# A change to a kernel

A Trainium2 kernel in raw Bass. Each change is traced through the code before it is run; then its result is given, and at the end why.

## The inputs

From the reference program:

~~~python
kernel_name = 'mk_decoder_preln_d1_seqx_r4_682b52'
~~~

The reference program's inputs, by name, type and shape:

~~~text
x: float32 [8, 512, 256]
ctx_1024: float32 [8, 64, 256]
mask_BxSxS2_if1: int32 [8, 512, 64]
L0_attn_w_qkv: float32 [768, 256]
L0_attn_w_out: float32 [256, 256]
L0_xattn_Wq: float32 [256, 256]
L0_xattn_bq: float32 [256]
L0_xattn_Wk: float32 [256, 256]
L0_xattn_bk: float32 [256]
L0_xattn_Wv: float32 [256, 256]
L0_xattn_bv: float32 [256]
L0_xattn_Wo: float32 [256, 256]
L0_xattn_bo: float32 [256]
L0_ffn_Wqkv: float32 [768, 256]
L0_ffn_bqkv: float32 [768]
L0_ffn_Wo: float32 [256, 256]
L0_ffn_bo: float32 [256]
L0_ffn_g1: float32 [256]
L0_ffn_be1: float32 [256]
L0_ffn_g2: float32 [256]
L0_ffn_be2: float32 [256]
L0_ffn_Wg: float32 [8, 256]
L0_ffn_W1: float32 [8, 256, 1024]
L0_ffn_b1: float32 [8, 1024]
L0_ffn_W2: float32 [8, 1024, 256]
L0_ffn_b2: float32 [8, 256]
~~~

## The kernel

This version passes the check below. Parts that the changes do not touch are left out, as marked.

~~~python
from contextlib import ExitStack
from itertools import islice
import concourse.bass as bass
from concourse import mybir
F32 = mybir.dt.float32
BF16 = mybir.dt.bfloat16
I32 = mybir.dt.int32
U32 = mybir.dt.uint32
ALU = mybir.AluOpType
ACT = mybir.ActivationFunctionType
AX = mybir.AxisListType
P = 128
B, S, D = 8, 512, 256
KD = D // P
TILES = S // P
# ... lines 16 to 34 left out
        self.sem = ctx.enter_context(nc.semaphore(name))
        self.per, self.ahead = per, ahead
    def count(self, n, k):
        return n * self.per + (k + self.ahead)
# ... lines 39 to 61 left out
CROSS_FILLS = ["s3", "oT0", "oT1", "out0", "out1", "xT2_0", "xT2_1", "q2_0", "q2_1", "shiftT2", "out2_0", "out2_1"]
FRONT_FILLS = ["xT0", "xT1", "q0", "k0", "q1", "k1"]
FILLS = ["s3", "oT0", "oT1", "out0", "out1", "v0", "v1", "xT2_0", "xT2_1", "q2_0", "q2_1", "vg", "shiftT", "ctxT",
# ... lines 65 to 67 left out
CROSS_MAX, WINDOW_MAX = 2 * TILES, 30
EARLY_MAX = 4
EARLY_BEFORE_S2 = min(EARLY_MAX, 1)
SCORE_MAX = CROSS_MAX + WINDOW_MAX
BEFORE_S3, BEFORE_HEADS, BEFORE_OUT0, BEFORE_OUT1, BEFORE_V0, BEFORE_V1, BEFORE_Q0, BEFORE_Q1, BEFORE_VG = 6, 8, 10, 12, 14, 16, 18, 20, 22
CROSS_EXP, WINDOW_EXP = PAIRS, 9 * GROUPS
CROSS_SUMS, WINDOW_SUMS = KD, GROUPS
# ... lines 75 to 78 left out
def attention_program(nc, t, mem, later_loads):
    ctx = ExitStack()
    with ctx:
        def sb(name, shape, dt=F32):
            return ctx.enter_context(nc.sbuf_tensor(name, shape, dt))
        def signal(name, per, ahead=0):
            return Signal(ctx, nc, name, per, ahead)
        def cross_signal(name, per, ahead=0):
            return Signal(ctx, nc, name, per, ahead - per)
        identf = sb("identf", [P, P])
        ident = sb("ident", [P, P], BF16)
# ... lines 90 to 94 left out
        w_qkv = sb("w_qkv", [P, KD, 3 * D])
# ... lines 96 to 118 left out
        xT = sb("xT", [P, KD, S])
# ... lines 120 to 125 left out
        top = sb("top", [P, TILES, HEADS])
        top_prefix = sb("top_prefix", [P, 2, HEADS])
        top2 = sb("top2", [P, TILES, HEADS])
        shift = sb("shift", [P, TILES, P], BF16)
        shiftT = sb("shiftT", [P, S], BF16)
        shift2, shiftT2 = shift, shiftT
        probs = sb("probs", [P, 2, GROUP_COLS])
        rden = sb("rden", [P, S])
# ... lines 134 to 137 left out
        oT = sb("oT", [P, KD, S])
# ... lines 139 to 153 left out
        ps_max = mem["ps_a"]
        ps_exp = mem["ps_b"]
        ps_out = mem["ps_c"]
        ps_work = mem["ps_d"]
        first_loaded = signal("first_loaded", 0)
        consts_loaded = signal("consts_loaded", 0)
        consts_set = signal("consts_set", 0)
# ... lines 161 to 175 left out
        work_full = signal("work_full", len(FILLS), len(FRONT_FILLS) - len(CROSS_FILLS))
        xT_ready = signal("xT_ready", KD)
# ... lines 178 to 184 left out
        v_ready = signal("v_ready", 2)
        vprefix_ready = signal("vprefix_ready", 1)
        max_full = signal("max_full", SCORE_MAX, EARLY_MAX - CROSS_MAX)
        max_free = signal("max_free", SCORE_MAX, 2 + EARLY_MAX - CROSS_MAX)
        top_joined = signal("top_joined", 1)
        shift_hi = signal("shift_hi", 1)
        shift_ready = signal("shift_ready", 1)
        shiftT_ready = signal("shiftT_ready", 1)
# ... lines 193 to 196 left out
        exp_full = signal("exp_full", CROSS_EXP + WINDOW_EXP, -CROSS_EXP)
        exp_done = signal("exp_done", CROSS_EXP + WINDOW_EXP, 2 - CROSS_EXP)
        probs_cut = signal("probs_cut", 2 * HEADS)
        probs_used = signal("probs_used", CROSS_SUMS + WINDOW_SUMS, 2 - CROSS_SUMS)
# ... lines 201 to 266 left out
        def work_claim(pe, n, name):
            order, j = work_place(n, name)
            if j >= 2:
                pe.wait_ge(*released(n, order[j - 2]))
            elif order is FIRST_FILLS:
                pe.wait_ge(*released(-1, FRONT_FILLS[j - 2]))
            elif order is not FRONT_FILLS:
                pe.wait_ge(*released(n - 1, FILLS[j - 2]))
            return ps_work[:, j % 2, :]
        def work_take(eng, n, name):
            order, j = work_place(n, name)
            if order is FRONT_FILLS:
                filled = j + 1
            elif order is FIRST_FILLS:
                filled = len(FRONT_FILLS) + j + 1
            elif order is CROSS_FILLS:
                filled = work_full.count(n, j + 1 - len(FRONT_FILLS))
            else:
                filled = work_full.count(n, j + 1)
            eng.wait_ge(work_full.sem, filled)
            return ps_work[:, j % 2, :]
        with nc.Block() as block:
# ... lines 289 to 529 left out
                def shift_parts(n, tops, out, hi, ready):
                    nc.vector.tensor_scalar(out[:, :, 0:HEADS], tops[:, :, :], -1.0, None,
                                            ALU.mult).then_inc(hi.sem, 1)
                    dve.wait_ge(hi.sem, hi.count(n, 1))
                    nc.vector.scalar_tensor_tensor(out[:, :, HEADS:2 * HEADS], tops[:, :, :], -1.0,
                                                   out[:, :, 0:HEADS], ALU.mult, ALU.subtract
                                                   ).then_inc(ready.sem, 1)
# ... lines 537 to 671 left out
                def exps(n, user, fills):
                    for f, (lo, width) in fills:
                        act.wait_ge(exp_full.sem, exp_full.count(n, f + 1))
                        nc.scalar.activation(probs[:, user % 2, lo:lo + width], ps_exp[:, f % 2, 0:width],
                                             ACT.Exp).then_inc(exp_done.sem, 1)
# ... lines 677 to 686 left out
                def values(n, i):
                    copy_out(n, f"v{i}", v_ready, lambda ps: [
                        (v_ones[:, 2 * i:2 * i + 2, :, 0:HD], ps.rearrange("p (c h w) -> p c h w", c=2, w=HD))])
# ... lines 690 to 787 left out
            def _(pe):
# ... lines 789 to 803 left out
                def values(n, i):
                    ps = work_claim(pe, n, f"v{i}")
                    for c in (2 * i, 2 * i + 1):
                        for k in range(KD):
                            mm = nc.tensor.matmul(ps[:, (c % 2) * D:(c % 2 + 1) * D], xT[:, k, c * P:(c + 1) * P],
                                                  w_qkv[:, k, 2 * D:3 * D], start=(k == 0 and c % 2 == 0),
                                                  stop=(k == KD - 1), skip_group_check=True)
                    mm.then_inc(work_full.sem, 1)
# ... lines 812 to 842 left out
                def shift_transposes(n, name, src, ready):
                    ps = work_claim(pe, n, name)
                    pe.wait_ge(ready.sem, ready.count(n, 1))
                    for c in range(TILES):
                        mm = nc.tensor.transpose(ps.bitcast(BF16)[:, c * P:(c + 1) * P], src[:, c, :], ident[:, :])
                    mm.then_inc(work_full.sem, 1)
# ... lines 849 to 932 left out
                def source_keys(n):
                    ps = work_claim(pe, n, "k2")
                    pe.wait_ge(ctxT_ready.sem, ctxT_ready.count(n, 1))
                    for tile in range(KD):
                        for k in range(KD):
                            mm = nc.tensor.matmul(ps[:, tile * CTX:(tile + 1) * CTX], w_k2[:, k, tile * P:(tile + 1) * P],
                                                  ctxT[:, k, 0, :], start=(tile == 0 and k == 0), stop=(k == KD - 1),
                                                  skip_group_check=True)
# ... lines 941 to 961 left out
                def context_scores(n, tile, query_tiles):
# ... lines 963 to 965 left out
                    for c in query_tiles:
# ... lines 967 to 973 left out
                        for j in range(8):
                            mm = nc.tensor.matmul(ps[:, j * CTX:(j + 1) * CTX], q2_rows[0:SPLIT_ROWS, 8 * tile + j, c * P:(c + 1) * P],
                                                  k2_rows[0:SPLIT_ROWS, 8 * tile + j, :], start=False, stop=True,
                                                  skip_group_check=True)
# ... lines 978 to 1007 left out
                def iteration(n, window=True, cross=True, last=False):
                    def maxima(lo, hi):
                        if window:
                            for f in range(max(lo, EARLY_MAX), hi):
                                window_scores(n, f)
# ... lines 1013 to 1132 left out
E, DF = 8, 1024
KF = DF // P
MH, MD = 4, 64
M_SCALE = MD ** -0.5
POS = 16
# ... lines 1138 to 1152 stand in the diff
        "token0": ([P, TILES], F32, "c_token0"),
        "tile_rows": ([P, 64], F32, "c_tile_rows"),
# ... lines 1155 to 1161 stand in the diff
    for name, (shape, dt, src) in shapes.items():
# ... lines 1163 to 1169 stand in the diff
        else:
            loads.append((tensor[:, :], t[src]))
    return consts, loads
def mixing_program(nc, t, mem, consts, keep):
    ctx = ExitStack()
    with ctx:
        def sb(name, shape, dt=F32):
            return ctx.enter_context(nc.sbuf_tensor(name, shape, dt))
        def signal(name, per, ahead=0):
# ... lines 1179 to 1188 stand in the diff
        x_in = sb("m_x_in", [P, TILES, D])
        stats = sb("m_stats", [P, TILES, 6])
# ... lines 1191 to 1196 left out
        rstd1 = sb("m_rstd1", [P, TILES])
        xn = sb("m_xn", [P, TILES, D])
# ... lines 1199 to 1211 stand in the diff
        yT = oT
        best = sb("m_best", [P, TILES])
# ... lines 1214 to 1216 left out
        chosen = sb("m_chosen", [P, TILES, E], BF16)
# ... lines 1218 to 1221 left out
        next_row = sb("m_next_row", [P, 2, E])
# ... lines 1223 to 1232 left out
        row_b = sb("m_row_b", [P, TABLE])
        row_f = sb("m_row_f", [P, TABLE])
# ... lines 1235 to 1241 stand in the diff
        ln_stats = signal("m_ln_stats", TILES)
        ln_moments = signal("m_ln_moments", TILES)
# ... lines 1244 to 1252 left out
        y_ready = route_signal("m_y_ready", TILES)
# ... lines 1254 to 1271 stand in the diff
        is_best_ready = route_signal("m_is_best_ready", 1)
# ... lines 1273 to 1278 left out
        next_row_ready = route_signal("m_next_row_ready", 1, 1)
        place_ready = route_signal("m_place_ready", 1, 1)
# ... lines 1281 to 1289 left out
        sp_passed = signal("m_waits_passed_sync", 0)
# ... lines 1291 to 1299 stand in the diff
            if isinstance(n, int) and n == 0:
                j = MIX_WORK.index(name)
                return MIX_WORK, j, j % 2
            order = ROUTE_FILLS if isinstance(n, int) and n == NGROUPS else MIX_FILLS
            j = order.index(name)
            return order, j, (j + len(MIX_WORK)) % 2
        def work_claim(pe, n, name):
            order, j, bank = work_place(n, name)
            if j >= 2:
                pe.wait_ge(*released(n, order[j - 2]))
            elif order is not MIX_WORK:
                pe.wait_ge(*released(n - 1, MIX_FILLS[j - 2]))
            return ps_work[:, bank, :]
        def work_take(eng, n, name):
# ... lines 1314 to 1319 stand in the diff
                def load_x(m):
# ... lines 1321 to 1340 left out
                    load_rows(n)
# ... lines 1342 to 1348 stand in the diff
                with sp.Fori(1, NGROUPS - 1) as n:
# ... lines 1350 to 1357 left out
            @block.gpsimd
# ... lines 1359 to 1375 stand in the diff
                def bias(n):
                    pool.wait_ge(ln_done.sem, ln_done.count(n, TILES))
                    nc.gpsimd.tensor_tensor(xnb[:, :, :], xn[:, :, :], b_o[:, :].unsqueeze(1).broadcast_to([P, TILES, D]),
                                            ALU.add).then_inc(xnb_ready.sem, 1)
# ... lines 1380 to 1410 left out
            def _(dve):
                def ln_statistics(m):
                    dve.wait_ge(x_loaded.sem, x_loaded.count(m, 16 * B))
                    layernorm_statistics(nc, dve, x_in, stats, moments, passed, ln_stats, ln_moments, m)
                def ln_apply(m):
# ... lines 1416 to 1446 stand in the diff
                        ps = work_take(dve, n, f"out{i}")
                        nc.vector.tensor_tensor(mixed[:, 2 * i:2 * i + 2, :], ps.rearrange("p (c d) -> p c d", c=2),
                                                xnb[:, 2 * i:2 * i + 2, :], ALU.add).then_inc(mixed_ready.sem, 1)
                    dve.wait_ge(mixed_ready.sem, mixed_ready.count(n, 2))
# ... lines 1451 to 1462 left out
                def choose(n):
                    wide = [P, TILES, E]
# ... lines 1465 to 1467 left out
                    nc.vector.tensor_tensor(is_best[:, :, :], ps, best[:, :].unsqueeze(2).broadcast_to(wide),
                                            ALU.is_equal).then_inc(is_best_ready.sem, 1)
                    dve.wait_ge(is_best_ready.sem, is_best_ready.count(n, 1))
                    nc.vector.tensor_tensor(order[:, :, :], is_best[:, :, :], descending[:, :].unsqueeze(1).broadcast_to(wide),
                                            ALU.mult).then_inc(order_ready.sem, 1)
                    dve.wait_ge(order_ready.sem, order_ready.count(n, 1))
                    nc.vector.tensor_reduce(first[:, :], order[:, :, :], AX.X, ALU.max).then_inc(first_ready.sem, 1)
                    dve.wait_ge(first_ready.sem, first_ready.count(n, 1))
                    nc.vector.tensor_tensor(chosen[:, :, :], order[:, :, :], first[:, :].unsqueeze(2).broadcast_to(wide),
# ... lines 1477 to 1488 stand in the diff
                    dve.wait_ge(own_place_ready.sem, own_place_ready.count(n, 1))
                    nc.vector.tensor_reduce(slot_f[:, :], own_place[:, :, :], AX.X, ALU.add).then_inc(slot_f_ready.sem, 1)
                    dve.wait_ge(slot_f_ready.sem, slot_f_ready.count(n, 1))
                    nc.vector.tensor_copy(slot[:, :], slot_f[:, :]).then_inc(slot_ready.sem, 1)
                    dve.wait_ge(next_row_ready.sem, next_row_ready.count(n, 1))
# ... lines 1494 to 1519 stand in the diff
                        nonlocal done
                        done += 1
                        instruction.then_inc(tables.sem, 1)
                        dve.wait_ge(tables.sem, done)
                    dve.wait_ge(next_row_kept.sem, NGROUPS + 1)
                    nc.vector.tensor_copy(filler_row[:, :], next_row[:, 0, :]).then_inc(tables.sem, 1)
                    then(nc.vector.tensor_tensor(counts[:, :], next_row[:, 0, :], region0[:, :], ALU.subtract))
                    wide = [P, E, 64]
# ... lines 1528 to 1530 left out
                    wide = [P, E, E]
# ... lines 1532 to 1534 left out
                    wide = [P, TABLE, E]
# ... lines 1536 to 1540 left out
                    then(nc.vector.tensor_reduce(step0[:, :], passed_tiles[:, :, :], AX.X, ALU.add))
                    then(nc.vector.tensor_tensor(row_a[:, :], steps[:, :], step0[:, :], ALU.subtract))
                    then(nc.vector.tensor_scalar(row_b[:, :], row_a[:, :], float(P), None, ALU.mult))
                    then(nc.vector.scalar_tensor_tensor(row_f[:, :], expert_f[:, :], float(REGION), row_b[:, :],
# ... lines 1545 to 1553 stand in the diff
                iteration(0, route=False)
                with dve.Fori(1, NGROUPS - 1) as n:
                    iteration(n)
                iteration(NGROUPS - 1, last=True)
                iteration(NGROUPS, work=False)
# ... lines 1559 to 1565 stand in the diff
                            nc.scalar.activation(xT[:, k, :], ps, ACT.Copy).then_inc(xT_ready.sem, 1)
                        for tile in range(KD):
                            ps = work_take(act, n, f"q{tile}")
                            nc.scalar.activation(qT[:, tile, :], ps, ACT.Identity, scale=M_SCALE,
# ... lines 1570 to 1592 stand in the diff
                iteration(NGROUPS, work=False)
            @block.tensor
            def _(pe):
                def features(n):
                    for k in range(KD):
# ... lines 1598 to 1601 left out
                        mm.then_inc(work_full.sem, 1)
                def queries_or_keys(n, tiles):
                    pe.wait_ge(xT_ready.sem, xT_ready.count(n, KD))
                    for j in tiles:
                        ps = work_claim(pe, n, ("q0", "q1", "k0", "k1")[j])
                        for k in range(KD):
# ... lines 1608 to 1667 stand in the diff
                        pe.wait_ge(out_free.sem, out_free.count(n, 2 * i + 2 - TILES))
# ... lines 1669 to 1673 left out
                        mm.then_inc(work_full.sem, 1)
# ... lines 1675 to 1681 left out
                def logits(n):
# ... lines 1683 to 1689 left out
                def ranks(n):
                    ps = work_claim(pe, n, "ranks")
                    pe.wait_ge(chosen_ready.sem, chosen_ready.count(n, 1))
                    nc.tensor.matmul(ps[:, 0:TILES * E], before[:, :], chosen[:, :, :].rearrange("p c e -> p (c e)"),
                                     start=True, stop=False, skip_group_check=True)
                    for c in range(TILES - 1):
                        later = TILES - 1 - c
# ... lines 1697 to 1737 stand in the diff
                with pe.Fori(1, NGROUPS) as n:
                    iteration(n)
                iteration(NGROUPS, work=False)
UNROLL = 4
ROUNDS = STEPS // UNROLL
def expert_program(nc, t, mem, identf, keep):
    ctx = ExitStack()
    with ctx:
        def sb(name, shape, dt=F32):
            return ctx.enter_context(nc.sbuf_tensor(name, shape, dt))
        def signal(name, per, ahead=0):
            return Signal(ctx, nc, name, per, ahead)
# ... lines 1750 to 1756 left out
        yT = sb("e_yT", [P, 2, KD * P])
# ... lines 1758 to 1769 left out
        ps_out, ps_yT = mem["ps_c"], mem["ps_d"]
        w1, w2, b1 = keep["w1"], keep["w2"], keep["b1"]
        consts_loaded = signal("e_consts_loaded", 0)
        consts_set = signal("e_consts_set", 0)
        row_loaded = [signal(f"e_row_loaded{u}", 16) for u in range(UNROLL)]
        yT_full = signal("e_yT_full", 1)
        yT_ready = signal("e_yT_ready", 1)
# ... lines 1777 to 1779 left out
        out_full = signal("e_out_full", 1)
# ... lines 1781 to 1958 left out
        mem = {name: ctx.enter_context(nc.psum_tensor(name, [P, 2, 512], F32)) for name in ("ps_a", "ps_b", "ps_c", "ps_d")}
        consts, loads = mixing_constants(ctx, nc, t)
# ... lines 1961 to 1971 left out
    own = np.where(i[None, :] <= i[:, None], 0, NEG)
    previous = np.where(i[None, :] > i[:, None], 0, NEG)
    first = np.where(i[None, :] < PREFIX, 0, previous)
    col = np.arange(D)
    odd = (col % 32) // HD
# ... lines 1977 to 1979 left out
    sel_head = np.zeros((P, MH, P))
# ... lines 1981 to 2033 left out
~~~

## The check

Each version is built for the chip and then run in the instruction-level simulator with its race detector on. The run must end, and the outputs must be finite and agree with the reference within bounds. A version can fail by a data race, a semaphore race, a deadlock, NaN or inf, wrong values, a read of memory that it has not written, or a refusal by the build. The simulator fills memory that was never written with NaN and refuses most reads of bytes that still belong to an earlier tile.

## Change 1, to the kernel above

~~~diff
--- before.py
+++ after.py
@@ -1138,15 +1138,14 @@
 NGROUPS = S // (TILES * POS)
 STEPS = B * S // P + E
 TABLE = STEPS + 2
-ROUTE_FILLS = ["out0", "out1", "yT0", "yT1", "logits", "ranks", "totals"]
-MIX_FILLS = ["xT0", "xT1", "q0", "q1", "out0", "out1", "k0", "k1", "v0", "v1", "yT0", "yT1", "logits",
-             "shiftT", "ranks", "totals"]
+CONSTS_SET = 7
+ROUTE_FILLS = ["out0", "out1", "yT0", "yT1", "logits", "ranks"]
+MIX_FILLS = ["xT0", "xT1", "q0", "q1", "out0", "out1", "k0", "k1", "v0", "v1", "yT0", "yT1", "logits", "ranks"]
 MIX_WORK = [f for f in MIX_FILLS if f not in ROUTE_FILLS]
 def mixing_constants(ctx, nc, t):
     shapes = {
         "identf": ([P, P], F32, "c_identity"), "ident": ([P, P], BF16, "c_identity16"),
         "mask_pos": ([P, P], BF16, "c_mask_pos"),
-        "sel_head": ([P, MH, P], BF16, "c_sel_head"),
         "before": ([P, P], BF16, "c_before"),
         "descending": ([P, E], F32, "c_descending"),
         "region0": ([P, E], F32, "c_region0"),
@@ -1155,7 +1154,7 @@
         "upto": ([P, E * E], F32, "c_upto"),
         "steps": ([P, TABLE], F32, "c_steps"),
         "w_qkv": ([P, KD, 3 * D], F32, "m_w_qkvT"), "w_o": ([P, KD, D], F32, "m_w_oT"), "w_g": ([P, KD, E], F32, "m_w_gT"),
-        "b_q": ([P, KD], F32, "m_b_q"), "b_k": ([P, KD], F32, "m_b_k"), "b_v": ([P, D], F32, "m_b_v"),
+        "b_q": ([P, KD], F32, "m_b_q"), "b_k": ([P, KD], F32, "m_b_k"), "b_v": ([P, KD], F32, "m_b_v"),
         "b_o": ([P, D], F32, "m_b_o"), "g1": ([P, D], F32, "m_g1"), "be1": ([P, D], F32, "m_be1"),
     }
     consts, loads = {}, []
@@ -1163,7 +1162,9 @@
         tensor = consts[name] = ctx.enter_context(nc.sbuf_tensor("m_" + name, shape, dt))
         if name.startswith("w_"):
             loads.append((tensor[:, :, :], t[src].rearrange("(k p) n -> p k n", p=P)))
-        elif name in ("b_v", "b_o", "g1", "be1"):
+        elif name == "b_v":
+            loads.extend((tensor[:, k:k + 1], t[src][k * P:(k + 1) * P].unsqueeze(1)) for k in range(KD))
+        elif name in ("b_o", "g1", "be1"):
             loads.append((tensor[:, :], t[src].partition_broadcast(P)))
         elif len(shape) == 3:
             loads.append((tensor[:, :, :], t[src]))
@@ -1179,10 +1180,9 @@
             return Signal(ctx, nc, name, per, ahead)
         def route_signal(name, per, ahead=0):
             return Signal(ctx, nc, name, per, ahead - per)
-        (identf, ident, mask_pos, sel_head, before, descending, region0, token0, tile_rows, upto, steps,
+        (identf, ident, mask_pos, before, descending, region0, token0, tile_rows, upto, steps,
          w_qkv, w_o, w_g, b_q, b_k, b_v, b_o, g1, be1) = consts.values()
         ones16 = sb("ones16", [P, P], BF16)
-        ones64 = sb("ones64", [P, MD])
         b_qs = sb("m_b_qs", [P, KD])
         half = sb("m_half", [P, TILES])
         eps = sb("m_eps", [P, TILES])
@@ -1199,13 +1199,13 @@
         xnb = sb("m_xnb", [P, TILES, D])
         xT = sb("m_xT", [P, KD, S])
         qT = sb("m_qT", [P, KD, S])
-        kT = sb("m_kT", [P, MH, S])
+        kT = sb("m_kT", [P, KD, S])
         v = sb("m_v", [P, TILES, D])
-        top = sb("m_top", [P, TILES, MH])
-        shift = sb("m_shift", [P, TILES, P], BF16)
-        shiftT = sb("m_shiftT", [P, S], BF16)
-        probs = sb("m_probs", [P, 2, MH * P])
-        rden = sb("m_rden", [P, 2, D])
+        least = sb("m_least", [P, TILES, 2, MH // 2])
+        probs = sb("m_probs", [P, TILES, MH * P])
+        total = sb("m_total", [P, TILES, MH])
+        scale = sb("m_scale", [P, TILES, MH])
+        probsT = sb("m_probsT", [P, 2, MH * P])
         oT = sb("m_oT", [P, KD, S])
         mixed = sb("m_mixed", [P, TILES, D])
         rows = sb("m_rows", [P, TILES, ROW])
@@ -1235,7 +1235,7 @@
         tile_need = probs[:, 0, :].rearrange("p (e k) -> p e k", e=E)
         gone = probs[:, 1, 0:TABLE * E].rearrange("p (j e) -> p j e", e=E)
         passed_tiles = qT[:, 0, 0:TABLE * E].rearrange("p (j e) -> p j e", e=E)
-        ps_max, ps_exp, ps_out, ps_work = mem["ps_a"], mem["ps_b"], mem["ps_c"], mem["ps_d"]
+        ps_pair, ps_turned, ps_work = (mem["ps_a"], mem["ps_b"]), mem["ps_c"], mem["ps_d"]
         consts_set = signal("m_consts_set", 0)
         x_loaded = signal("m_x_loaded", 16 * B)
         rows_loaded = signal("m_rows_loaded", 16 * B)
@@ -1254,18 +1254,17 @@
         work_full = signal("m_work_full", len(MIX_FILLS), -len(ROUTE_FILLS))
         xT_ready = signal("m_xT_ready", KD)
         q_ready = signal("m_q_ready", KD)
-        k_ready = signal("m_k_ready", MH)
+        k_ready = signal("m_k_ready", KD)
         v_ready = signal("m_v_ready", 2)
-        max_full = signal("m_max_full", TILES)
-        max_free = signal("m_max_free", TILES, 2)
-        shift_hi = signal("m_shift_hi", 1)
-        shift_ready = signal("m_shift_ready", 1)
-        shiftT_ready = signal("m_shiftT_ready", 1)
-        exp_full = signal("m_exp_full", TILES)
-        exp_done = signal("m_exp_done", TILES, 2)
-        probs_used = signal("m_probs_used", TILES, 2)
-        recip_done = signal("m_recip_done", TILES)
-        out_free = signal("m_out_free", TILES, 2)
+        scores_full = signal("m_scores_full", TILES // 2)
+        least_ready = signal("m_least_ready", TILES)
+        exp_done = signal("m_exp_done", TILES)
+        scale_ready = signal("m_scale_ready", TILES)
+        probs_ready = signal("m_probs_ready", TILES)
+        turned = signal("m_turned", TILES, TILES)
+        probsT_ready = signal("m_probsT_ready", TILES, 2)
+        out_full = signal("m_out_full", TILES, 2)
+        out_free = signal("m_out_free", TILES, TILES)
         mixed_ready = route_signal("m_mixed_ready", 2)
         yT_ready = route_signal("m_yT_ready", KD)
         best_ready = route_signal("m_best_ready", 1)
@@ -1291,9 +1290,9 @@
         def released(n, name):
             kind, k = name.rstrip("01"), int(name[-1]) if name[-1] in "01" else 0
             sig, count = {
-                "xT": (xT_ready, k + 1), "q": (q_ready, k + 1), "k": (k_ready, 2 * k + 2), "v": (v_ready, k + 1),
-                "shiftT": (shiftT_ready, 1), "out": (mixed_ready, k + 1), "yT": (yT_ready, k + 1),
-                "logits": (is_best_ready, 1), "ranks": (place_ready, 1), "totals": (next_row_ready, 1),
+                "xT": (xT_ready, k + 1), "q": (q_ready, k + 1), "k": (k_ready, k + 1), "v": (v_ready, k + 1),
+                "out": (mixed_ready, k + 1), "yT": (yT_ready, k + 1),
+                "logits": (is_best_ready, 1), "ranks": (next_row_ready, 1),
             }[kind]
             return sig.sem, sig.count(n, count)
         def work_place(n, name):
@@ -1314,6 +1313,10 @@
             order, j, bank = work_place(n, name)
             eng.wait_ge(work_full.sem, j + 1 if order is MIX_WORK else work_full.count(n, j + 1))
             return ps_work[:, bank, :]
+        def scores_of(c):
+            return ps_pair[c // 2][:, :, D * (c % 2):D * (c % 2 + 1)]
+        def output_of(c):
+            return ps_pair[c // 2][:, c % 2, 0:D]
         with nc.Block() as block:
             @block.sync
             def _(sp):
@@ -1342,7 +1345,7 @@
                 load_x(0)
                 sp.dma_start(keep["b1"][:, :], t["e_b1"]).then_inc(weights_loaded.sem, 16)
                 iteration(0, False)
-                sp.wait_ge(consts_set.sem, 9)
+                sp.wait_ge(consts_set.sem, CONSTS_SET)
                 for i in range(1, SPARE_TILES):
                     sp.dma_start(t["sorted"][E * REGION + i * P:E * REGION + (i + 1) * P, :],
                                  filler[:, :]).then_inc(filler_sent.sem, 16)
@@ -1359,17 +1362,14 @@
             def _(pool):
                 nc.gpsimd.memset(half[:, :], -0.5).then_inc(consts_set.sem, 1)
                 nc.gpsimd.memset(eps[:, :], EPS).then_inc(consts_set.sem, 1)
-                nc.gpsimd.memset(shift[:, :, :], 0.0).then_inc(consts_set.sem, 1)
                 nc.gpsimd.memset(ones16[:, :], 1.0).then_inc(consts_set.sem, 1)
-                nc.gpsimd.memset(ones64[:, :], 1.0).then_inc(consts_set.sem, 1)
-                nc.gpsimd.memset(kT[:, :, :], 0.0).then_inc(consts_set.sem, 1)
                 nc.gpsimd.memset(rows[:, :, 2 * D:ROW], 0.0).then_inc(consts_set.sem, 1)
                 nc.gpsimd.memset(filler[:, :], 0.0).then_inc(consts_set.sem, 1)
-                pool.wait_ge(consts_set.sem, 8)
+                pool.wait_ge(consts_set.sem, CONSTS_SET - 2)
                 nc.gpsimd.memset(filler[:, 2 * D:2 * D + 1], NO_TOKEN).then_inc(consts_set.sem, 1)
                 nc.gpsimd.tensor_scalar(b_qs[:, :], b_q[:, :], M_SCALE, None, ALU.mult).then_inc(consts_set.sem, 1)
                 nc.gpsimd.tensor_copy(token[:, :], token0[:, :]).then_inc(token_next.sem, 1)
-                pool.wait_ge(consts_set.sem, 10)
+                pool.wait_ge(consts_set.sem, CONSTS_SET)
                 pool.dma_start(t["sorted"][E * REGION:E * REGION + P, :], filler[:, :]).then_inc(rows_sent.sem, 16)
                 def ln_first(m):
                     layernorm_rstd(nc, pool, moments, veps, eps[:, :], half[:, :], rstd, ln_moments, ln_veps, ln_rstd, m)
@@ -1416,31 +1416,24 @@
                     if not (isinstance(m, int) and m == 0):
                         dve.wait_ge(xnb_ready.sem, xnb_ready.count(m, 0))
                     layernorm_apply(nc, dve, x_in, xn, moments, rstd, ln_rstd, ln_done, m)
-                def values(n):
-                    for i in range(2):
-                        ps = work_take(dve, n, f"v{i}")
-                        nc.vector.tensor_tensor(v[:, 2 * i:2 * i + 2, :], ps.rearrange("p (c d) -> p c d", c=2),
-                                                b_v[:, :].unsqueeze(1).broadcast_to([P, 2, D]),
-                                                ALU.add).then_inc(v_ready.sem, 1)
-                def maxima(n):
-                    for c in range(TILES):
-                        dve.wait_ge(max_full.sem, max_full.count(n, c + 1))
-                        nc.vector.tensor_reduce(top[:, c, :], ps_max[:, c % 2, :].rearrange("p (h k) -> p h k", h=MH),
-                                                AX.X, ALU.max).then_inc(max_free.sem, 1)
-                def shift_parts(n):
-                    dve.wait_ge(max_free.sem, max_free.count(n, TILES))
-                    nc.vector.tensor_scalar(shift[:, :, 0:MH], top[:, :, :], -1.0, None, ALU.mult).then_inc(shift_hi.sem, 1)
-                    dve.wait_ge(shift_hi.sem, shift_hi.count(n, 1))
-                    nc.vector.scalar_tensor_tensor(shift[:, :, MH:2 * MH], top[:, :, :], -1.0, shift[:, :, 0:MH],
-                                                   ALU.mult, ALU.subtract).then_inc(shift_ready.sem, 1)
+                def maxima(n, pair):
+                    dve.wait_ge(scores_full.sem, scores_full.count(n, pair + 1))
+                    for odd in range(2):
+                        nc.vector.tensor_reduce(least[:, 2 * pair:2 * pair + 2, odd, :],
+                                                ps_pair[pair][:, odd, :].rearrange("p (c a k) -> p c a k", c=2, k=P), AX.X, ALU.max,
+                                                negate=True).then_inc(least_ready.sem, 1)
                 def normalise(n, c):
-                    dve.wait_ge(probs_used.sem, probs_used.count(n, c + 1))
-                    nc.vector.reciprocal(rden[:, c % 2, :], ps_out[:, c % 2, D:2 * D]).then_inc(recip_done.sem, 1)
-                    dve.wait_ge(recip_done.sem, recip_done.count(n, c + 1))
-                    nc.vector.tensor_tensor(oT[:, :, c * P:(c + 1) * P],
-                                            ps_out[:, c % 2, 0:D].rearrange("p (t q) -> p t q", t=KD),
-                                            rden[:, c % 2, :].rearrange("p (t q) -> p t q", t=KD),
-                                            ALU.mult).then_inc(out_free.sem, 1)
+                    dve.wait_ge(exp_done.sem, exp_done.count(n, c + 1))
+                    nc.vector.reciprocal(scale[:, c, :], total[:, c, :]).then_inc(scale_ready.sem, 1)
+                    dve.wait_ge(scale_ready.sem, scale_ready.count(n, c + 1))
+                    own = probs[:, c, :].rearrange("p (h k) -> p h k", h=MH)
+                    nc.vector.tensor_tensor(own, own, scale[:, c, :].unsqueeze(2).broadcast_to([P, MH, P]),
+                                            ALU.mult).then_inc(probs_ready.sem, 1)
+                def take_output(n, c):
+                    dve.wait_ge(out_full.sem, out_full.count(n, c + 1))
+                    nc.vector.tensor_tensor(oT[:, :, c * P:(c + 1) * P], output_of(c).rearrange("p (t q) -> p t q", t=KD),
+                                            b_v[:, :].unsqueeze(2).broadcast_to([P, KD, P]),
+                                            ALU.add).then_inc(out_free.sem, 1)
                 def post_norm_statistics(n):
                     dve.wait_ge(xnb_ready.sem, xnb_ready.count(n, 0))
                     for i in range(2):
@@ -1477,12 +1470,12 @@
                                             ALU.is_equal).then_inc(chosen_ready.sem, 1)
                 def slots(n):
                     wide = [P, TILES, E]
-                    ps = work_take(dve, n, "ranks")[:, 0:TILES * E].rearrange("p (c e) -> p c e", c=TILES)
+                    bank = work_take(dve, n, "ranks")
+                    ps, totals = bank[:, 0:TILES * E].rearrange("p (c e) -> p c e", c=TILES), bank[:, TILES * E:(TILES + 1) * E]
                     dve.wait_ge(next_row_kept.sem, next_row_kept.count(n, 0))
                     nc.vector.tensor_tensor(place[:, :, :], ps, next_row[:, 0, :].unsqueeze(1).broadcast_to(wide),
                                             ALU.add).then_inc(place_ready.sem, 1)
-                    ps = work_take(dve, n, "totals")[:, 0:E]
-                    nc.vector.tensor_tensor(next_row[:, 1, :], ps, next_row[:, 0, :], ALU.add).then_inc(next_row_ready.sem, 1)
+                    nc.vector.tensor_tensor(next_row[:, 1, :], totals, next_row[:, 0, :], ALU.add).then_inc(next_row_ready.sem, 1)
                     dve.wait_ge(place_ready.sem, place_ready.count(n, 1))
                     nc.vector.tensor_tensor(own_place[:, :, :], place[:, :, :], chosen[:, :, :],
                                             ALU.mult).then_inc(own_place_ready.sem, 1)
@@ -1494,26 +1487,29 @@
                     nc.vector.tensor_copy(next_row[:, 0, :], next_row[:, 1, :]).then_inc(next_row_kept.sem, 1)
                 def iteration(n, work=True, route=True, last=False):
                     if route:
+                        take_output(n - 1, TILES - 1)
                         post_norm_statistics(n)
                         post_norm_apply(n)
                     if work:
-                        values(n)
-                    if work:
-                        maxima(n)
-                        shift_parts(n)
+                        maxima(n, 0)
+                        if not last:
+                            ln_statistics(n + 1)
+                        normalise(n, 0)
+                        normalise(n, 1)
+                        maxima(n, 1)
                     if route:
                         choose(n)
                     if work:
+                        normalise(n, 2)
+                        take_output(n, 0)
+                        normalise(n, 3)
+                        take_output(n, 1)
                         if not last:
-                            ln_statistics(n + 1)
-                        normalise(n, 0)
+                            ln_apply(n + 1)
                     if route:
                         slots(n)
                     if work:
-                        if not last:
-                            ln_apply(n + 1)
-                        for c in range(1, TILES):
-                            normalise(n, c)
+                        take_output(n, 2)
                 def step_tables():
                     done = 1
                     def then(instruction):
@@ -1545,9 +1541,8 @@
                                                         ALU.mult, ALU.add))
                     then(nc.vector.tensor_copy(keep["row_table"][:, :], row_f[:, :]))
                     then(nc.vector.tensor_scalar(keep["expert_table"][:, :], expert_f[:, :], float(E - 1), None, ALU.min))
-                dve.wait_ge(consts_set.sem, 10)
-                dve.sem_inc(max_free.sem, 2)
-                dve.sem_inc(out_free.sem, 2)
+                dve.wait_ge(consts_set.sem, CONSTS_SET)
+                dve.sem_inc(out_free.sem, TILES)
                 nc.vector.tensor_copy(next_row[:, 0, :], region0[:, :]).then_inc(next_row_kept.sem, 1)
                 ln_statistics(0)
                 ln_apply(0)
@@ -1559,7 +1554,21 @@
                 step_tables()
             @block.scalar
             def _(act):
+                def exps(n, c):
+                    act.wait_ge(least_ready.sem, least_ready.count(n, 2 * (c // 2) + 2))
+                    act.wait_ge(turned.sem, turned.count(n, c + 1 - TILES))
+                    for h in range(MH):
+                        done = nc.scalar.activation(probs[:, c, h * P:(h + 1) * P], scores_of(c)[:, h % 2, P * (h // 2):P * (h // 2) + P],
+                                                    ACT.Exp, bias=least[:, c, h % 2, h // 2:h // 2 + 1],
+                                                    accum_out=total[:, c, h:h + 1])
+                    done.then_inc(exp_done.sem, 1)
+                def turn(n, c):
+                    act.wait_ge(turned.sem, turned.count(n, c + 1))
+                    act.wait_ge(out_full.sem, out_full.count(n, c - 1))
+                    nc.scalar.activation(probsT[:, c % 2, :], ps_turned[:, c % 2, :], ACT.Copy).then_inc(probsT_ready.sem, 1)
                 def iteration(n, work=True, route=True):
+                    if route:
+                        turn(n - 1, TILES - 1)
                     if work:
                         for k in range(KD):
                             ps = work_take(act, n, f"xT{k}")
@@ -1570,23 +1579,26 @@
                                                  bias=b_qs[:, tile:tile + 1]).then_inc(q_ready.sem, 1)
                         for tile in range(KD):
                             ps = work_take(act, n, f"k{tile}")
-                            for odd in range(2):
-                                own = slice(MD * odd, MD * odd + MD)
-                                nc.scalar.activation(kT[own, 2 * tile + odd, :], ps[own, :], ACT.Identity,
-                                                     bias=b_k[own, tile:tile + 1]).then_inc(k_ready.sem, 1)
+                            nc.scalar.activation(kT[:, tile, :], ps, ACT.Identity,
+                                                 bias=b_k[:, tile:tile + 1]).then_inc(k_ready.sem, 1)
+                        for i in range(2):
+                            ps = work_take(act, n, f"v{i}")
+                            nc.scalar.activation(v[:, 2 * i:2 * i + 2, :], ps.rearrange("p (c d) -> p c d", c=2),
+                                                 ACT.Copy).then_inc(v_ready.sem, 1)
+                        exps(n, 0)
+                        exps(n, 1)
                     if route:
                         for k in range(KD):
                             ps = work_take(act, n, f"yT{k}")
                             nc.scalar.activation(yT[:, k, :], ps, ACT.Copy).then_inc(yT_ready.sem, 1)
                     if work:
-                        ps = work_take(act, n, "shiftT")
-                        nc.scalar.activation(shiftT[:, :], ps.bitcast(BF16)[:, 0:S], ACT.Copy).then_inc(shiftT_ready.sem, 1)
-                        for c in range(TILES):
-                            act.wait_ge(probs_used.sem, probs_used.count(n, c - 1))
-                            act.wait_ge(exp_full.sem, exp_full.count(n, c + 1))
-                            nc.scalar.activation(probs[:, c % 2, :], ps_exp[:, c % 2, :], ACT.Exp).then_inc(exp_done.sem, 1)
-                act.wait_ge(consts_set.sem, 10)
-                act.sem_inc(exp_done.sem, 2)
+                        turn(n, 0)
+                        turn(n, 1)
+                        exps(n, 2)
+                        exps(n, 3)
+                        turn(n, 2)
+                act.wait_ge(consts_set.sem, CONSTS_SET)
+                act.sem_inc(probsT_ready.sem, 2)
                 iteration(0, route=False)
                 with act.Fori(1, NGROUPS) as n:
                     iteration(n)
@@ -1608,60 +1620,48 @@
                             mm = nc.tensor.matmul(ps, w_qkv[:, k, j * P:(j + 1) * P], xT[:, k, :],
                                                   start=(k == 0), stop=(k == KD - 1))
                         mm.then_inc(work_full.sem, 1)
-                def all_values(n):
-                    for i in range(2):
-                        ps = work_claim(pe, n, f"v{i}")
-                        for c in (2 * i, 2 * i + 1):
-                            for k in range(KD):
-                                mm = nc.tensor.matmul(ps[:, (c % 2) * D:(c % 2 + 1) * D], xT[:, k, c * P:(c + 1) * P],
-                                                      w_qkv[:, k, 2 * D:3 * D], start=(k == 0 and c % 2 == 0),
-                                                      stop=(k == KD - 1), skip_group_check=True)
-                        mm.then_inc(work_full.sem, 1)
+                def projected_values(n, i):
+                    ps = work_claim(pe, n, f"v{i}")
+                    for c in (2 * i, 2 * i + 1):
+                        for k in range(KD):
+                            mm = nc.tensor.matmul(ps[:, (c % 2) * D:(c % 2 + 1) * D], xT[:, k, c * P:(c + 1) * P],
+                                                  w_qkv[:, k, 2 * D:3 * D], start=(k == 0 and c % 2 == 0),
+                                                  stop=(k == KD - 1), skip_group_check=True)
+                    mm.then_inc(work_full.sem, 1)
                 wide = mask_pos[:, :].unsqueeze(1).broadcast_to([P, MH, P])
-                def add(out, lhsT, rhs):
-                    return nc.tensor.matmul(out, lhsT, rhs, start=False, stop=True, skip_group_check=True)
-                def scores(n):
-                    pe.wait_ge(q_ready.sem, q_ready.count(n, KD))
-                    pe.wait_ge(k_ready.sem, k_ready.count(n, MH))
-                    for c in range(TILES):
-                        pe.wait_ge(max_free.sem, max_free.count(n, c - 1))
-                        ps = ps_max[:, c % 2, :]
-                        nc.tensor.matmul(ps.rearrange("p (h k) -> p h k", h=MH), ident[:, :], wide, start=True, stop=False,
-                                         skip_group_check=True)
+                def scores(n, pair):
+                    if pair == 0:
+                        pe.wait_ge(q_ready.sem, q_ready.count(n, KD))
+                        pe.wait_ge(k_ready.sem, k_ready.count(n, KD))
+                    pe.wait_ge(out_free.sem, out_free.count(n, 2 * pair + 2 - TILES))
+                    for odd in range(2):
+                        nc.tensor.matmul(ps_pair[pair][:, odd, :].rearrange("p (h k) -> p h k", h=MH), ident[:, :], wide,
+                                         start=True, stop=False, skip_group_check=True)
+                    for c in (2 * pair, 2 * pair + 1):
                         for h in range(MH):
-                            mm = add(ps[:, h * P:(h + 1) * P], qT[:, h // 2, c * P:(c + 1) * P], kT[:, h, c * P:(c + 1) * P])
-                        mm.then_inc(max_full.sem, 1)
-                def shift_transposes(n):
-                    ps = work_claim(pe, n, "shiftT")
-                    pe.wait_ge(shift_ready.sem, shift_ready.count(n, 1))
-                    for c in range(TILES):
-                        mm = nc.tensor.transpose(ps.bitcast(BF16)[:, c * P:(c + 1) * P], shift[:, c, :], ident[:, :])
-                    mm.then_inc(work_full.sem, 1)
-                def shifted(n, c):
-                    pe.wait_ge(exp_done.sem, exp_done.count(n, c - 1))
-                    ps = ps_exp[:, c % 2, :]
-                    nc.tensor.matmul(ps.rearrange("p (h k) -> p h k", h=MH), ident[:, :], wide, start=True, stop=False,
-                                     skip_group_check=True)
+                            own = slice(MD * (h % 2), MD * (h % 2) + MD)
+                            mm = nc.tensor.matmul(scores_of(c)[:, h % 2, P * (h // 2):P * (h // 2) + P],
+                                                  qT[own, h // 2, c * P:(c + 1) * P], kT[own, h // 2, c * P:(c + 1) * P],
+                                                  start=False, stop=True, skip_group_check=True)
+                    mm.then_inc(scores_full.sem, 1)
+                def probs_transposes(n, c):
+                    pe.wait_ge(probs_ready.sem, probs_ready.count(n, c + 1))
+                    pe.wait_ge(probsT_ready.sem, probsT_ready.count(n, c - 1))
                     for h in range(MH):
-                        add(ps[:, h * P:(h + 1) * P], kT[:, h, c * P:(c + 1) * P], qT[:, h // 2, c * P:(c + 1) * P])
-                    if c == 0:
-                        pe.wait_ge(shiftT_ready.sem, shiftT_ready.count(n, 1))
-                    for h in range(MH):
-                        mm = add(ps[:, h * P:(h + 1) * P], sel_head[:, h, :], shiftT[:, c * P:(c + 1) * P])
-                    mm.then_inc(exp_full.sem, 1)
+                        mm = nc.tensor.transpose(ps_turned[:, c % 2, h * P:(h + 1) * P], probs[:, c, h * P:(h + 1) * P], identf[:, :])
+                    mm.then_inc(turned.sem, 1)
                 def values(n, c):
                     if c == 0:
                         pe.wait_ge(v_ready.sem, v_ready.count(n, 2))
-                    pe.wait_ge(out_free.sem, out_free.count(n, c - 1))
-                    pe.wait_ge(exp_done.sem, exp_done.count(n, c + 1))
-                    for side in range(2):
-                        for h in range(MH):
-                            lo, col = MD * (h % 2), D * side + P * (h // 2)
-                            mm = nc.tensor.matmul(ps_out[lo:lo + MD, c % 2, col:col + P],
-                                                  v[:, c, MD * h:MD * h + MD] if side == 0 else ones64[:, :],
-                                                  probs[:, c % 2, h * P:(h + 1) * P],
-                                                  start=(side == 0 and h < 2), stop=True, skip_group_check=True)
-                    mm.then_inc(probs_used.sem, 1)
+                    if c % 2 == 0:
+                        pe.wait_ge(exp_done.sem, exp_done.count(n, c + 2))
+                    pe.wait_ge(probsT_ready.sem, probsT_ready.count(n, c + 1))
+                    for h in range(MH):
+                        lo, col = MD * (h % 2), P * (h // 2)
+                        mm = nc.tensor.matmul(output_of(c)[lo:lo + MD, col:col + P], v[:, c, MD * h:MD * h + MD],
+                                              probsT[:, c % 2, h * P:(h + 1) * P],
+                                              start=(h < 2), stop=True, skip_group_check=True)
+                    mm.then_inc(out_full.sem, 1)
                 def output(n):
                     for i in range(2):
                         ps = work_claim(pe, n, f"out{i}")
@@ -1697,41 +1697,44 @@
                         mm = nc.tensor.matmul(ps[:, (c + 1) * E:TILES * E].rearrange("p (c e) -> p c e", e=E), ones16[:, :],
                                               chosen[:, c, :].unsqueeze(1).broadcast_to([P, later, E]), start=False,
                                               stop=True, skip_group_check=True)
-                    mm.then_inc(work_full.sem, 1)
-                    ps = work_claim(pe, n, "totals")
                     for c in range(TILES):
-                        mm = nc.tensor.matmul(ps[:, 0:E], ones16[:, :], chosen[:, c, :], start=(c == 0), stop=(c == TILES - 1))
+                        mm = nc.tensor.matmul(ps[:, TILES * E:(TILES + 1) * E], ones16[:, :], chosen[:, c, :], start=False,
+                                              stop=True, skip_group_check=True)
                     mm.then_inc(work_full.sem, 1)
                 def iteration(n, work=True, route=True):
                     if work:
                         features(n)
+                    if route:
+                        values(n - 1, TILES - 1)
+                    if work:
                         queries_or_keys(n, (0, 1))
                     if route:
                         output(n)
                     if work:
                         queries_or_keys(n, (2, 3))
-                        all_values(n)
+                        projected_values(n, 0)
+                        scores(n, 0)
+                        projected_values(n, 1)
+                        scores(n, 1)
                     if route:
                         y_features(n)
                     if work:
-                        scores(n)
+                        probs_transposes(n, 0)
+                        probs_transposes(n, 1)
                     if route:
                         logits(n)
                     if work:
-                        shift_transposes(n)
-                        shifted(n, 0)
-                        shifted(n, 1)
                         values(n, 0)
+                        values(n, 1)
+                        probs_transposes(n, 2)
                     if route:
                         ranks(n)
                     if work:
-                        shifted(n, 2)
-                        values(n, 1)
-                        shifted(n, 3)
+                        probs_transposes(n, 3)
                         values(n, 2)
-                        values(n, 3)
-                pe.wait_ge(consts_set.sem, 10)
-                pe.sem_inc(probs_used.sem, 2)
+                pe.wait_ge(consts_set.sem, CONSTS_SET)
+                pe.sem_inc(turned.sem, TILES)
+                pe.sem_inc(out_full.sem, 2)
                 pe.sem_inc(next_row_ready.sem, 1)
                 pe.sem_inc(place_ready.sem, 1)
                 iteration(0, route=False)
~~~

### Trace

1. Hunks in order.
- Fill lists: `shiftT` and `totals` go. MIX_FILLS has 14 names, ROUTE_FILLS 6, MIX_WORK 8. `CONSTS_SET = 7`.
- Constants: `sel_head` goes; `b_v` becomes [P, KD], loaded by two column DMAs.
- Buffers: `kT` [P,2,512], `probs` four slots, new `least`, `total`, `scale`, `probsT`; `shift`, `shiftT`, `rden`, `top`, `ones64` go.
- PSUM: ps_a and ps_b hold scores and then outputs, ps_c the transposed probabilities, ps_d the work fills.
- Semaphores: the shift, max and recip ones, `exp_full` and `probs_used` are replaced by scores_full, least_ready, scale_ready, probs_ready, turned, probsT_ready, out_full.
- `released`, sync and pool counts; DVE maxima, normalise, take_output, slots; ACT exps, turn and v copies; PE scores, transposes, values, ranks; new order in the DVE, ACT and PE iterations.

2. Constants. The dict holds 10 + 3 + 6 = 19 entries and the tuple has 10 + 9 names in the same order. Memsets before the pool wait: half, eps, ones16, rows, filler = 5 = CONSTS_SET - 2. The marker and `b_qs` make 7, which every other printed wait asks for. The extra load makes up for the dropped `sel_head` one, so `loads` keeps its length; its consumer is left out.

3. Work fills. `work_full` counts 14n + j + 1 - 6. Iteration 0 makes 8 fills, and n=1, j=0 asks for 9. Parity (j+8)%2 continues because 8 and 14 are even. For NGROUPS, 14N-6 fills precede, and j=0 asks for 14N-5. Agreed.

4. Does n=1 overwrite v0 or v1? `released(0, "logits")` asks is_best_ready for 0, and `released(0, "ranks")` asks next_row_ready for 1, met by PE's own `sem_inc`. Neither covers v0 (bank 0) or v1 (bank 1). PE did pass `pe.wait_ge(v_ready.sem, v_ready.count(n, 2))` in values(0,0), so both reads are over. For n=2 the counts are 1 and 2, met by DVE's route iteration 1. That closes it.

5. Ranks and totals. The first matmul has start=True on columns 0:32, 128 output partitions, so bits clear across the bank. Totals at 32:40 with start=False overwrite once, then add; the Trainium skill's PSUM page gives this rule. DVE reads place first and totals second, and the release is next_row_ready, from the second read. `chosen` is rewritten only after work_full, now raised after the totals.

6. Scores banks. Head h uses partitions 0-63 or 64-127 of both qT and kT, and bank h%2. Could two row tiles hit one bank? Rows 0-63 always go to bank 0 and rows 64-127 to bank 1, so the different-row-tile collision named by the PSUM page does not arise. The mask matmul starts each whole bank; head matmuls add.

7. Maxima. Bank `odd`, columns (c a k), gives least[c, odd, a], and h = 2a + odd. exps reads column 256(c%2) + 128(h//2) with bias least[c, h%2, h//2]: the same head. Output and reduced input are both [P,2,2]. `negate=True` makes the bias -max. least_ready gains 4 per iteration; c=0 waits 4n+2, c=2 waits 4n+4, so DVE has left both banks before ACT reads.

8. turned: count 4n+k+4, seeded 4. exps(0,0) asks 1; exps(1,0) asks 5, met by transpose (0,0). turn(0,0) asks 5; turn(n,3) asks 4n+8. probsT_ready, seeded 2: transposes(0,0) ask 1, transposes(0,2) ask 3 = turn(0,0) done, transposes(1,0) ask 5 = turn(0,2) done. values(0,0) asks 3. Each bank of ps_c is free when written.

9. out_full, seeded 2: turn(0,2) asks 3 = values(0,0) done with probsT slot 0; turn(1,0) asks 5 = values(0,2) done. take_output(0,0) asks 3. out_free, seeded 4: scores(1,0) ask 6, scores(1,1) ask 8, and output(1) asks 6 and 8, all of group 0. These agree.

10. Output banks over scores. values(n,0) writes ps_a bank 0 after exp_done 4n+2, so exps 0 and 1 are over. values(n,1) uses bank 1 under the same wait. values(n,2) waits 4n+4; values(n,3) runs in the next iteration, later on PE, before scores(n+1,1). DVE reads bank 0 while PE writes bank 1. Heads 0 and 1 start their own quadrants; heads 2 and 3 overwrite cleared columns.

11. `yT = oT`. Does take_output(n,0) overwrite features that logits(n) reads? PE runs logits(n) before values(n,0), the Trainium skill says matmuls complete in program order, and take_output waits for out_full. ACT's yT write follows output(n) through out0 and out1, mixed_ready and the yT fills. Closed both ways.

12. Late group 3. v chunk 3 is read by values(n-1,3), ahead of projected_values(n,0) on PE; ACT writes v only after that fill. probs[:,c] is rewritten only after turned. `scale` and `total` follow the same chain. ACT puts only exp_done on its fourth exp. The skill calls that queue strict FIFO, and `accum_out` is its own [P,1] slice per head; a risk remains, since FIFO is not quite a completion rule.

13. Values. The output partition is 64(h%2)+d with t = h//2, feature 128t+p, and `b_v[:, k]` holds features kP to kP+127. Normalised probabilities sum to one, so adding the bias afterwards is equal. `mask_pos` had served both orientations, so the query-row one is unchanged. fp32 transposes with identf go into fp32 PSUM.

14. Deadlock. PE: features, values(n-1,3), q, output, k, v0, scores 0, v1, scores 1, y_features, transposes 0 and 1, logits, values 0 and 1, transposes 2, ranks, transposes 3, values 2. ACT reaches turn(n-1,3) first, fed by transposes(n-1,3) at the end of the previous trip. DVE take_output(n-1,3) needs values(n-1,3), which precedes every PE wait on mixed_ready. k0 waits for out0, taken by DVE next. choose needs logits, which needs yT, after exps 0 and 1, after maxima 0. normalise 2 needs exps 2, after turn 1 and maxima 1. values 2 needs turn 2, after exps 3. No cycle among these three.

15. ln_apply(n+1) now precedes slots(n). If pool handles slot(n) before the rstd of n+1, DVE would stick. Pool's order is left out. ln_statistics(n+1) already preceded slots(n), so the printed lines show no cycle.

16. Aliases `tile_need`, `gone`, `passed_tiles` fit probs slots 0 and 1 and qT; step_tables runs after take_output(N-1,3). SBUF: probs +4 KiB, probsT +4 KiB, kT -4 KiB, rden -2 KiB, shift, shiftT, sel_head about -3 KiB, b_v about -1 KiB: a net drop. One fewer semaphore.

17. Every printed count, bank and index closes. The riskiest new access is the output written over scores in ps_a and ps_b, closed by `pe.wait_ge(exp_done.sem, exp_done.count(n, c + 2))`. Residual doubt is pool's unseen order and the single exp_done for four exps. The forecast is a pass.

Verdict before the run: it passes the check (chance of passing: 77 in 100).

### Result

The version passed the check. It also gave the right result on a Trainium2 chip.

## Why change 1 passed

A near version failed with a data race:

~~~text
PsumBankConflict: PSUM bank conflict (core 0): DVE READ(ps_a) and the earlier PE WRITE(ps_a) both use PSUM bank 0, partitions 0-31, and nothing orders them: the earlier instruction is PE instruction #4125 and engine DVE is only synchronized with PE instructions through #4122.
Prior Instruction I-5620 :  PE Matmult out=[dt.float32@ps_a_set+384:[[1024, 128], [1, 128]]] in=[dt.float32@m_kT_set+640:[[1024, 64], [1, 128]], dt.float32@m_qT_set+640:[[1024, 64], [1, 128]]] start_tensor_calc=False stop_tensor_calc=True tile_size=(64, 128) tile_position=(0, 0) 
[cut]
~~~

From that version to this one (the hunks that bear on the fault; one other is left out):

~~~diff
--- before.py
+++ after.py
@@ -1257,5 +1257,5 @@
         k_ready = signal("m_k_ready", KD)
         v_ready = signal("m_v_ready", 2)
-        scores_full = signal("m_scores_full", TILES)
+        scores_full = signal("m_scores_full", TILES // 2)
         least_ready = signal("m_least_ready", TILES)
         exp_done = signal("m_exp_done", TILES)
@@ -1417,8 +1417,10 @@
                         dve.wait_ge(xnb_ready.sem, xnb_ready.count(m, 0))
                     layernorm_apply(nc, dve, x_in, xn, moments, rstd, ln_rstd, ln_done, m)
-                def maxima(n, c):
-                    dve.wait_ge(scores_full.sem, scores_full.count(n, c + 1))
-                    nc.vector.tensor_reduce(least[:, c, :, :], scores_of(c).rearrange("p o (a k) -> p o a k", k=P), AX.X, ALU.max,
-                                            negate=True).then_inc(least_ready.sem, 1)
+                def maxima(n, pair):
+                    dve.wait_ge(scores_full.sem, scores_full.count(n, pair + 1))
+                    for odd in range(2):
+                        nc.vector.tensor_reduce(least[:, 2 * pair:2 * pair + 2, odd, :],
+                                                ps_pair[pair][:, odd, :].rearrange("p (c a k) -> p c a k", c=2, k=P), AX.X, ALU.max,
+                                                negate=True).then_inc(least_ready.sem, 1)
                 def normalise(n, c):
                     dve.wait_ge(exp_done.sem, exp_done.count(n, c + 1))
@@ -1491,11 +1493,9 @@
                     if work:
                         maxima(n, 0)
-                        maxima(n, 1)
                         if not last:
                             ln_statistics(n + 1)
                         normalise(n, 0)
                         normalise(n, 1)
-                        maxima(n, 2)
-                        maxima(n, 3)
+                        maxima(n, 1)
                     if route:
                         choose(n)
@@ -1556,5 +1556,5 @@
             def _(act):
                 def exps(n, c):
-                    act.wait_ge(least_ready.sem, least_ready.count(n, c + 1))
+                    act.wait_ge(least_ready.sem, least_ready.count(n, 2 * (c // 2) + 2))
                     act.wait_ge(turned.sem, turned.count(n, c + 1 - TILES))
                     for h in range(MH):
@@ -1644,5 +1644,5 @@
                                                   qT[own, h // 2, c * P:(c + 1) * P], kT[own, h // 2, c * P:(c + 1) * P],
                                                   start=False, stop=True, skip_group_check=True)
-                        mm.then_inc(scores_full.sem, 1)
+                    mm.then_inc(scores_full.sem, 1)
                 def probs_transposes(n, c):
                     pe.wait_ge(probs_ready.sem, probs_ready.count(n, c + 1))
~~~

The easiest place to break is the hand-over of a score bank from PE to DVE. Each head writes bank h % 2 of `ps_pair[pair]`, so both tiles c of a pair write both banks. A read after the first tile alone would meet PE still writing the second tile into the same bank.

What keeps it right is the dedented `mm.then_inc(scores_full.sem, 1)`, issued once after both tiles, with `scores_full` at `TILES // 2` per group and `dve.wait_ge(scores_full.sem, scores_full.count(n, pair + 1))`. DVE then reads one whole bank per instruction, and ACT waits for both reductions through `least_ready.count(n, 2 * (c // 2) + 2)`.

The near version raised `scores_full` after each tile, and `maxima(n, c)` waited for `c + 1`. The message shows a PE matmul writing `ps_a_set+384`, with `m_qT_set+640` and `m_kT_set+640`. Offset 640 is k = 1 (512) plus 128, so c = 1, head 2, bank 0, columns 384 to 511. DVE was synchronised only through #4122 while the write was #4125; the reader is likely `maxima(n, 0)`.

The rule is stated by the message and by the Trainium skill's PSUM page: guard by bank and quadrant, not by address.

The trace in hindsight. The forecast was right. Step 7 checked the next hand-over, from DVE to ACT, on the printed counts: `least_ready` gains 4 per group, c=0 waits 4n+2 and c=2 waits 4n+4. It did not spell out that one `scores_full` increment covers both tiles of a pair, the point on which the near version failed; step 17 named the later reuse of the banks by the outputs as riskier.

Step 15 rested on pool's left-out order, and step 2 left the consumer of `loads` unseen. The simulator run settles pool's order as free of deadlock. Step 12's doubt about one `exp_done` for four exps is settled for the checker; the chip gave the right result in its run, which is not proof of the ordering.

To carry over. When several tiles' matmuls are re-laid so that they share a PSUM bank and quadrant, with no wait on the other engine between them, check that the semaphore count which that engine waits for is reached only after the last matmul of all those tiles, not after one tile's disjoint columns.
